# A change to a kernel

A Trainium2 kernel in Tile for eight cores. Each change is traced through the code before it is run; then its result is given, and at the end why.

## The inputs

From the reference program:

~~~python
kernel_name = 'mk_macaron_d2_jaxref_r8_35ed95'
~~~

The reference program's inputs, by name, type and shape, before any split over the cores:

~~~text
L0_attn_x: bfloat16 [8, 256, 256]
L0_attn_w_qkv: bfloat16 [256, 768]
L0_attn_w_proj: bfloat16 [256, 256]
L0_ffn_w1: bfloat16 [1024, 256]
L0_ffn_b1: bfloat16 [1024]
L0_ffn_w2: bfloat16 [256, 1024]
L0_ffn_b2: bfloat16 [256]
L1_attn_w_qkv: bfloat16 [256, 768]
L1_attn_w_g: bfloat16 [256, 256]
L1_attn_w_proj: bfloat16 [256, 256]
L1_attn_gn_weight: bfloat16 [256]
L1_attn_gn_bias: bfloat16 [256]
L1_ffn_gate_w: bfloat16 [626, 256]
L1_ffn_gate_b: bfloat16 [626]
L1_ffn_vector_pool: bfloat16 [625, 33, 256]
~~~

## The kernel

This version passes the check below.

~~~python
import numpy as np
import ml_dtypes
import concourse.bass as bass
from concourse import mybir
from concourse.replica_groups import CoreAddress, get_dma_mask_from_physical, logical_to_physical_core_id
F32 = mybir.dt.float32
BF16 = mybir.dt.bfloat16
U32 = mybir.dt.uint32
ALU = mybir.AluOpType
ACTF = mybir.ActivationFunctionType
AX = mybir.AxisListType
PSUM = bass.MemoryType.PSUM
LN_EPS = 1e-5
def input_shard_spec():
    return {"L0_attn_x": (("core_a", "core_b", "hbm"), None, None)}
def _rope_tables():
    p = np.arange(128)
    d = p % 16
    freq = 1.0 / 10000.0 ** ((d // 2) * 2 / 16.0)
    ang = freq[:, None] * np.arange(256)[None, :]
    sign = np.where(d % 2 == 0, -1.0, 1.0)[:, None]
    return np.stack([np.cos(ang), np.sin(ang) * sign], 1).astype(np.float32)
def _ret_tables():
    f = np.arange(256)
    i2 = (f // 2) * 2
    t = np.arange(256)
    freq = 1.0 / 10000.0 ** (i2 / 256.0)
    scale = ((i2 + 0.4 * 256) / (1.4 * 256))[:, None] ** (t[None, :] / 512.0)
    ang = freq[:, None] * t[None, :]
    sign = np.where(f % 2 == 0, -1.0, 1.0)[:, None]
    gam = (1.0 - 2.0 ** (-5.0 - (f // 16)))[:, None]
    cos, sin = np.cos(ang) * scale, np.sin(ang) * scale * sign
    dq, dk = gam ** t[None, :] * 0.25, gam ** (-t[None, :])
    tab = np.stack([cos * dq, sin * dq, cos * dk, sin * dk])
    tab = tab.reshape(4, 2, 128, 256).transpose(2, 0, 1, 3)
    return np.ascontiguousarray(tab).astype(np.float32)
def _bf_consts():
    p = np.arange(128)
    ident = np.eye(128)
    ones = np.ones((128, 128))
    pair = np.zeros((128, 512))
    for r in range(4):
        pair[r, r * 128:(r + 1) * 128] = 1.0
    causal = (p[:, None] <= p[None, :]).astype(np.float64)
    bd = (p[:, None] // 16 == p[None, :] // 16).astype(np.float64)
    return np.concatenate([ident, ones, pair, causal, bd], 1).astype(ml_dtypes.bfloat16)
def _f_consts():
    p = np.arange(128)
    c = np.zeros((128, 7), np.float32)
    c[:, 0] = p % 32 < 16
    c[:, 1] = p % 32 >= 16
    c[:, 2] = p % 32 == 16
    c[:, 3] = p % 32 == 0
    c[:, 4] = LN_EPS
    c[:, 5] = -0.5
    c[:, 6] = 0.5
    return c
def kernel(tc, ins, outs):
    nc = tc.nc
    out = outs[0]
    x_in = ins["L0_attn_x"]
    rope_d = nc.inline_tensor(_rope_tables(), name="rope_tab")
    ret_d = nc.inline_tensor(_ret_tables(), name="ret_tab")
    cb_d = nc.inline_tensor(_bf_consts(), name="bf_consts")
    cf_d = nc.inline_tensor(_f_consts(), name="f_consts")
    with (
        tc.sbuf_pool(name="const", bufs=1) as cp,
        tc.sbuf_pool(name="work", bufs=1) as wp,
        tc.sbuf_pool(name="rot", bufs=3) as rp,
        tc.sbuf_pool(name="probs", bufs=4) as rp4,
        tc.tile_pool(name="psum", bufs=1, space=PSUM) as psum,
    ):
        pa = tc.alloc_tile_pool(name="psum_a", bufs=1, space=PSUM)
        pin = tc.keep_in_program_order
        def table(f):
            tc.keep_in_program_order(nc.scalar.preload_act_table(f))
        def bank(pool, tag, dt=F32):
            return pool.tile([128, 512 if dt == F32 else 1024], dt, name=tag, tag=tag)
        wz = cp.tile([128, 512], BF16, name="wz")
        nc.vector.memset(wz[:], 0.0)
        b1r = cp.tile([128, 2, 128], BF16, name="b1r")
        nc.vector.memset(b1r[:], 0.0)
        rows = cp.tile([128, 256], BF16, name="rows")
        nc.vector.memset(rows[:], 0.0)
        gb2 = cp.tile([128, 626], BF16, name="gb2")
        nc.vector.memset(gb2[:], 0.0)
        msT = [cp.tile([128, 128], BF16, name=f"msT{b}") for b in range(2)]
        for b in range(2):
            nc.vector.memset(msT[b][:], 0.0)
        w1r = cp.tile([128, 2, 1024], BF16, name="w1r")
        xb = cp.tile([128, 2, 256], BF16, name="xb")
        cb = cp.tile([128, 1024], BF16, name="cb")
        cf = cp.tile([128, 7], F32, name="cf")
        w2n = cp.tile([128, 2, 1024], BF16, name="w2n")
        w1 = ins["L0_ffn_w1"]
        nc.sync.dma_start_transpose(out=w1r[:, 0], in_=w1[:, 0:128])
        nc.sync.dma_start_transpose(out=w1r[:, 1], in_=w1[:, 128:256])
        nc.scalar.dma_start(out=xb[:], in_=x_in[0].rearrange("(b p) f -> p b f", p=128))
        table(ACTF.Gelu)
        nc.sync.dma_start(out=cf[:], in_=cf_d[:, :])
        nc.sync.dma_start(out=w2n[:], in_=ins["L0_ffn_w2"].rearrange("(c p) f -> p c f", p=128))
        nc.sync.dma_start(out=cb[:, 0:128], in_=cb_d[:, 0:128])
        nc.sync.dma_start(out=b1r[0:4], in_=ins["L0_ffn_b1"].rearrange("(k r q) -> r k q", r=4, q=128))
        nc.sync.dma_start(out=cb[:, 128:768], in_=cb_d[:, 128:768])
        nc.sync.dma_start(out=rows[0:1, 0:256], in_=ins["L0_ffn_b2"].rearrange("(o n) -> o n", o=1))
        wqkv = cp.tile([128, 2, 768], BF16, name="wqkv")
        nc.sync.dma_start(out=wqkv[:], in_=ins["L0_attn_w_qkv"].rearrange("(c p) f -> p c f", p=128))
        rope = cp.tile([128, 2, 256], F32, name="rope")
        nc.sync.dma_start(out=rope[:], in_=rope_d[:, :, :])
        wpr = cp.tile([128, 2, 256], BF16, name="wpr")
        nc.sync.dma_start(out=wpr[:], in_=ins["L0_attn_w_proj"].rearrange("(c p) f -> p c f", p=128))
        rqkv = cp.tile([128, 2, 768], BF16, name="rqkv")
        nc.sync.dma_start(out=rqkv[:], in_=ins["L1_attn_w_qkv"].rearrange("(c p) f -> p c f", p=128))
        nc.sync.dma_start(out=gb2[1:2, :], in_=ins["L1_ffn_gate_b"].rearrange("(o n) -> o n", o=1))
        gT = cp.tile([128, 2, 640], BF16, name="gT")
        gwn = cp.tile([2, 256], BF16, name="gwn")
        gw = ins["L1_ffn_gate_w"]
        for c in range(2):
            nc.sync.dma_start_transpose(out=gT[:, c, 0:624], in_=gw[0:624, c * 128:(c + 1) * 128])
        nc.sync.dma_start(out=gwn[:], in_=gw[624:626])
        nc.sync.dma_start(out=cb[:, 768:1024], in_=cb_d[:, 768:1024])
        rtab = cp.tile([128, 4, 2, 256], F32, name="rtab")
        nc.sync.dma_start(out=rtab[:], in_=ret_d[:, :, :, :])
        wg = cp.tile([128, 2, 256], BF16, name="wg")
        nc.sync.dma_start(out=wg[:], in_=ins["L1_attn_w_g"].rearrange("(c p) f -> p c f", p=128))
        rpr = cp.tile([128, 2, 256], BF16, name="rpr")
        nc.sync.dma_start(out=rpr[:], in_=ins["L1_attn_w_proj"].rearrange("(c p) f -> p c f", p=128))
        gnb = cp.tile([128, 2, 256], BF16, name="gnb")
        nc.sync.dma_start(out=gnb[:, 0], in_=ins["L1_attn_gn_weight"][:].partition_broadcast(128))
        nc.sync.dma_start(out=gnb[:, 1], in_=ins["L1_attn_gn_bias"][:].partition_broadcast(128))
        ident, ones, pair = cb[:, 0:128], cb[:, 128:256], cb[:, 256:768]
        causal, bdm = cb[:, 768:896], cb[:, 896:1024]
        every = [cp.tile([128, 8, 256], BF16, name=f"every{b}") for b in range(2)]
        for b in range(2):
            nc.vector.memset(every[b][:], 0.0)
        onesf = cp.tile([128, 128], F32, name="onesf")
        nc.gpsimd.memset(onesf[:], 1.0)
        v = wp.tile([128, 2, 16, 17], BF16, name="v")
        nc.gpsimd.memset(v[:], 1.0)
        msp = wp.tile([128, 8, 2, 128], BF16, name="msp")
        nc.gpsimd.memset(msp[:], 0.0)
        def warm(ps, n):
            for _ in range(n):
                tc.keep_in_program_order(nc.tensor.matmul(ps[:, 0:512], wz[:, 0:128], wz[:], start=True, stop=True))
        x = [cp.tile([128, 256], F32, name=f"x{b}") for b in range(2)]
        def ln_rstd(xt, sqrt):
            st = rp.tile([128, 6], F32, name="bnst", tag="bnst")
            mv = rp.tile([128, 2], F32, name="bnmv", tag="bnmv")
            rs = rp.tile([128, 1], F32, name="bnrs", tag="bnrs")
            nc.vector.bn_stats(st[:], xt)
            nc.vector.bn_aggr(mv[:], st[:])
            if sqrt:
                nc.scalar.activation(rs[:], mv[:, 1:2], ACTF.Sqrt, bias=cf[:, 4:5])
                nc.vector.reciprocal(rs[:], rs[:])
            else:
                nc.vector.tensor_scalar(rs[:], mv[:, 1:2], LN_EPS, None, ALU.add)
                nc.gpsimd.tensor_tensor(rs[:], rs[:], cf[:, 5:6], ALU.pow)
            return mv, rs
        def ln_norm(xt, mv, rs, name, b):
            xn = wp.tile([128, 256], BF16, name=f"{name}n{b}")
            t = nc.vector.tensor_scalar(xn[:], xt, mv[:, 0:1], rs[:], ALU.subtract, ALU.mult)
            if name == "at":
                pin(t)
            return xn
        def transposed(xn, dst, ps, pinned=False):
            for c in range(2):
                t = nc.tensor.transpose(ps[:, c * 128:(c + 1) * 128], xn[:, c * 128:(c + 1) * 128], ident)
                if pinned:
                    pin(t)
            t = nc.scalar.copy(dst, ps[:, 0:256].rearrange("p (c t) -> p c t", c=2))
            if pinned:
                pin(t)
        def scales(part, n, name, ps):
            for k in range(n):
                pin(nc.tensor.matmul(ps[:, 0:1], onesf[:], part[:, k:k + 1], start=k == 0, stop=k == n - 1))
            inv = wp.tile([128, 1], F32, name=name + "inv")
            nc.vector.tensor_scalar(inv[:], ps[:, 0:1], 1.0 / 262144.0, 1e-8, ALU.mult, ALU.max)
            nc.vector.reciprocal(inv[:], inv[:])
            return inv
        xs = [xb[:, b] for b in range(2)]
        ws = bank(psum, "s0")
        warm(ws, 9)
        st1 = [ln_rstd(xs[b], False) for b in range(2)]
        p1 = wp.tile([128, 3], F32, name="p1")
        j1 = wp.tile([128, 1024], BF16, name="j1")
        nc.scalar.activation(j1[:], w1r[:, 0], ACTF.Abs, accum_out=p1[:, 0:1])
        nc.vector.tensor_reduce(p1[:, 1:2], w1r[:, 1, 0:512], AX.X, ALU.add, apply_absolute_value=True)
        nc.scalar.activation(j1[:, 0:512], w1r[:, 1, 512:1024], ACTF.Abs, accum_out=p1[:, 2:3])
        inv1 = scales(p1, 3, "w1", bank(psum, "s1"))
        warm(ws, 5)
        f1n = [ln_norm(xs[b], *st1[b], "f1", b) for b in range(2)]
        f1T = [wp.tile([128, 2, 128], BF16, name=f"f1T{b}") for b in range(2)]
        p2 = wp.tile([128, 2], F32, name="p2")
        nc.scalar.activation(j1[:], w2n[:, 0], ACTF.Abs, accum_out=p2[:, 0:1])
        for b in range(2):
            transposed(f1n[b][:], f1T[b][:], bank(psum, f"s{b}", BF16), True)
        warm(bank(pa, "t5"), 3)
        q1 = wp.tile([128, 2, 1024], BF16, name="q1")
        w1T = cp.tile([128, 2, 1024], BF16, name="w1T")
        for h in range(2):
            hs = slice(h * 512, (h + 1) * 512)
            pin(nc.vector.tensor_scalar(q1[:, :, hs], w1r[:, :, hs], inv1[:], 192.0, ALU.mult, ALU.add))
            nc.vector.tensor_scalar(q1[:, :, hs], q1[:, :, hs], 192.0, 1.0, ALU.subtract, ALU.min)
            nc.vector.tensor_scalar(w1T[:, :, hs], q1[:, :, hs], -1.0, None, ALU.max)
        def mm1(o, xT, h):
            pin(nc.tensor.matmul(o, b1r[:, h, :], pair, start=True, stop=False))
            for r in range(4):
                for c in range(2):
                    nc.tensor.matmul(o[:, r * 128:(r + 1) * 128], w1T[:, c, (4 * h + r) * 128:(4 * h + r + 1) * 128], xT[:, c, :], start=False, stop=r == 3 and c == 1)
        def gelu(hT, o, h):
            nc.scalar.activation(hT[:, 4 * h:4 * h + 4].rearrange("p j t -> p (j t)"), o, ACTF.Gelu)
        def mm2(hT, po):
            nc.tensor.matmul(po[:, 0:256], pair[:, 0:128], rows[:], start=True, stop=False)
            for j in range(8):
                nc.tensor.matmul(po[:, 0:256], hT[:, j, :], w2T[j // 2][:, j % 2, :], start=False, stop=j == 7)
        w2T = [cp.tile([128, 2, 256], BF16, name=f"w2T{i}") for i in range(4)]
        h1 = [wp.tile([128, 8, 128], BF16, name=f"f1h{b}") for b in range(2)]
        pin(nc.scalar.activation(j1[:], w2n[:, 1], ACTF.Abs, accum_out=p2[:, 1:2]))
        for h in range(2):
            for b in range(2):
                hp = bank(pa, f"t{2 * h + b}")
                mm1(hp[:], f1T[b], h)
                gelu(h1[b], hp[:], h)
            if h == 0:
                inv2 = scales(p2, 2, "w2", bank(psum, "s1"))
        q2 = wp.tile([128, 2, 1024], BF16, name="q2")
        for h in range(2):
            hs = slice(h * 512, (h + 1) * 512)
            nc.vector.tensor_scalar(q2[:, :, hs], w2n[:, :, hs], inv2[:], 192.0, ALU.mult, ALU.add)
            nc.vector.tensor_scalar(q2[:, :, hs], q2[:, :, hs], 193.0, 191.0, ALU.min, ALU.max)
            ps = bank(pa, f"t{4 + h}", BF16)
            for j in range(4):
                for c in range(2):
                    jj = 4 * h + j
                    nc.tensor.transpose(ps[:, j * 256 + c * 128:j * 256 + (c + 1) * 128], q2[:, c, jj * 128:(jj + 1) * 128], ident)
            o = [w2T[2 * h + i][:].rearrange("p j e -> p (j e)") for i in range(2)]
            nc.vector.tensor_scalar(o[0], ps[:, 0:512], 192.0, None, ALU.subtract)
            nc.scalar.activation(o[1], ps[:, 512:1024], ACTF.Copy, bias=-192.0)
        def swapped(w, name):
            wsw = cp.tile([128, 2, 512], BF16, name=name)
            sv = w[:, :, 0:512].rearrange("p c (i two) -> p c i two", two=2)
            dv = wsw[:].rearrange("p c (i two) -> p c i two", two=2)
            pin(nc.gpsimd.tensor_copy(dv[:, :, :, 0], sv[:, :, :, 1]))
            pin(nc.gpsimd.tensor_copy(dv[:, :, :, 1], sv[:, :, :, 0]))
            return wsw
        wsw = swapped(wqkv, "wsw")
        for b in range(2):
            po = bank(psum, f"s{b}")
            mm2(h1[b], po)
            nc.vector.scalar_tensor_tensor(x[b][:], po[:, 0:256], 0.5, xs[b], ALU.mult, ALU.add)
        table(ACTF.Exp)
        atT = wp.tile([128, 2, 256], BF16, name="atT")
        rot = [[bank(pa, f"t{c * 4 + i}") for i in range(2)] for c in range(2)]
        warm(rot[0][0], 8)
        sta = [ln_rstd(x[b][:], False) for b in range(2)]
        for b in range(2):
            xn = ln_norm(x[b][:], *sta[b], "at", b)
            transposed(xn[:], atT[:, :, b * 128:(b + 1) * 128], bank(psum, f"s{b}", BF16))
        q = wp.tile([128, 2, 256], BF16, name="atq")
        k = wp.tile([128, 2, 256], BF16, name="atk")
        qm = wp.tile([128, 2, 2, 256], BF16, name="atqm")
        km = wp.tile([128, 2, 2, 256], BF16, name="atkm")
        for c in range(2):
            for i, m in ((1, 2 + c), (0, c)):
                for a, ww in enumerate((wqkv, wsw)):
                    o = rot[c][i][:, a * 256:(a + 1) * 256]
                    for e in range(2):
                        nc.tensor.matmul(o, ww[:, e, m * 128:(m + 1) * 128], atT[:, e, :], start=e == 0, stop=e == 1)
        vps = bank(psum, "s0")
        for b in range(2):
            for e in range(2):
                nc.tensor.matmul(vps[:, b * 256:(b + 1) * 256], atT[:, e, b * 128:(b + 1) * 128], wqkv[:, e, 512:768], start=e == 0, stop=e == 1)
        def rotate(c, pick):
            for i, r in ((i, (q, k)[i]) for i in pick):
                add = nc.gpsimd if c == 1 or i == 1 else nc.vector
                t1 = rp.tile([128, 2, 256], F32, name="rot", tag="rot")
                nc.vector.tensor_tensor(t1[:].rearrange("p a t -> p (a t)"), rot[c][i][:], rope[:].rearrange("p a t -> p (a t)"), ALU.mult)
                add.tensor_tensor(r[:, c], t1[:, 0], t1[:, 1], ALU.add)
                masked(c, i)
        def masked(c, i, late=False):
            r = (q, k)[i]
            if c == 0 or late:
                for par in range(2):
                    if i == 0:
                        nc.vector.tensor_scalar(qm[:, par, c], r[:, c], cf[:, par:par + 1], None, ALU.mult)
                    else:
                        nc.scalar.activation(km[:, par, c], r[:, c], ACTF.Identity, scale=cf[:, par:par + 1], bias=cf[:, 2 + par:3 + par])
        units = [(c, b, half) for c in range(2) for b in range(2) for half in range(2)]
        on = [wp.tile([128, 2, 128], BF16, name=f"on{b}") for b in range(2)]
        ops, qxs, Ps = {}, {}, {}
        ring = {"S": 0, "T": 3}
        def take(name, lo):
            i = ring[name]
            ring[name] = lo + (i - lo + 1) % 3
            return bank(pa, f"t{i}")
        def s_matmul(n, S, gi, par):
            c, b, half = units[n]
            g = 2 * half + gi
            r = slice(32 * g, 32 * g + 32)
            nc.tensor.matmul(S[gi][:, par * 256:(par + 1) * 256], qm[r, par, c, b * 128:(b + 1) * 128], k[r, c, :], start=True, stop=True, tile_position=(32 * g, 0))
        def st_matmul(n, ST, gi, i):
            c, b, half = units[n]
            g = 2 * half + gi
            r = slice(32 * g, 32 * g + 32)
            par, sb = i // 2, i % 2
            nc.tensor.matmul(ST[gi][:, i * 128:(i + 1) * 128], km[r, par, c, sb * 128:(sb + 1) * 128], qxs[n][r, par, :], start=True, stop=True, tile_position=(32 * g, 0))
        def scores(ns, nt, fill=0):
            S = [take("S", 0), take("S", 0)] if ns is not None else None
            ST = [take("T", 3), take("T", 3)] if nt is not None else None
            if ST:
                warm(ST[0], fill)
            for i in range(4):
                if S and i % 2 == 0:
                    for gi in range(2):
                        s_matmul(ns, S, gi, i // 2)
                if ST:
                    for gi in range(2):
                        st_matmul(nt, ST, gi, i)
            if S:
                for gi in range(2):
                    c0 = 32 * (2 * units[ns][2] + gi)
                    dst = msp[:, ns].rearrange("p r e -> p (r e)")[:, c0 + 16:c0 + 16 + 112 + 1:112]
                    nc.vector.tensor_reduce(dst, S[gi][:].rearrange("p (r s) -> p r s", r=2), AX.X, ALU.max, negate=True)
            if ST:
                P = rp4.tile([128, 8, 128], BF16, name="P", tag="P")
                for gi in range(2):
                    nc.scalar.activation(P[:, gi * 4:(gi + 1) * 4].rearrange("p g t -> p (g t)"), ST[gi][:], ACTF.Exp, scale=0.25)
                Ps[nt] = P
        def shift(n):
            c, b, half = units[n]
            rs = slice(64 * half, 64 * half + 64)
            mps = bank(psum, "s1", BF16)
            for par in range(2):
                nc.tensor.transpose(mps[:, par * 128:(par + 1) * 128], msp[:, n, par], ident)
            mT = rp.tile([128, 2, 128], BF16, name="mT", tag="mT")
            nc.scalar.copy(mT[rs].rearrange("p r t -> p (r t)"), mps[rs, 0:256])
            qx = rp.tile([128, 2, 128], BF16, name="qx", tag="qx")
            nc.gpsimd.tensor_tensor(qx[rs], qm[rs, :, c, b * 128:(b + 1) * 128], mT[rs], ALU.add)
            qxs[n] = qx
        def values(n):
            c, b, half = units[n]
            if b == 0 and half == 0:
                ops[c] = bank(psum, "s0")
            ov = ops[c][:, b * 136:(b + 1) * 136].rearrange("p (h e) -> p h e", e=17)
            for g in range(4):
                for sb in range(2):
                    nc.tensor.matmul(ov[:, 4 * half + g, :], Ps[n][:, g * 2 + sb, :], v[:, sb, 8 * c + 4 * half + g, :], start=sb == 0, stop=sb == 1)
            if half == 1:
                ri = rp.tile([128, 8], F32, name="ri", tag="ri")
                nc.vector.reciprocal(ri[:], ov[:, :, 16])
                nc.vector.tensor_tensor(on[b][:, c].rearrange("p (h d) -> p h d", d=16), ov[:, :, 0:16], ri[:].unsqueeze(2).broadcast_to([128, 8, 16]), ALU.mult)
        rotate(0, (1, 0))
        nc.scalar.copy(v[:, :, :, 0:16], vps[:].rearrange("p (b h d) -> p b h d", b=2, d=16))
        wt = bank(pa, "t3")
        warm(wt, 2)
        rotate(1, (0,))
        scores(0, None)
        warm(wt, 3)
        scores(1, None)
        warm(wt, 2)
        pb = None
        def two(b):
            return pb.tile([128, 1024], F32, name=f"big{b}", tag=f"big{b}")
        def spare(b):
            return bank(pb, f"m{b}")
        gnh = cp.tile([128, 2, 256], F32, name="gnh")
        wvc = cp.tile([128, 2, 16, 16], BF16, name="wvc")
        vm = wp.tile([128, 2, 16], F32, name="vm")
        wv4 = rqkv[:, :, 512:768].rearrange("p c (h d) -> p c h d", d=16)
        pool_rows = ins["L1_ffn_vector_pool"].rearrange("v l h -> (v l) h")
        mine = [cp.tile([128, 256], BF16, name=f"mine{b}") for b in range(2)]
        state = {}
        parts = ((0, 114), (114, 626))
        def ln_T(name, b, keep, sqrt=False, n=2):
            if "ps" not in keep:
                keep["ps"] = two(b)
            mv, rs = ln_rstd(x[b][:], sqrt)
            warm(spare(b), n)
            yield
            xn = ln_norm(x[b][:], mv, rs, name, b)
            yield
            xT = wp.tile([128, 2, 128], BF16, name=f"{name}T{b}")
            transposed(xn[:], xT[:], bank(psum, f"s{1 - b}", BF16))
            keep["xT"], keep["xn"] = xT, xn
            yield
        def project(on_b, w, name, b):
            oT = wp.tile([128, 2, 128], BF16, name=f"{name}oT{b}")
            transposed(on_b, oT[:], bank(psum, f"s{1 - b}", BF16))
            yield
            ps = bank(psum, f"s{1 - b}")
            for c in range(2):
                nc.tensor.matmul(ps[:, 0:256], oT[:, c, :], w[:, c, :], start=c == 0, stop=c == 1)
            if b == 1:
                G = two(1)
                for lo, hi in reversed(parts):
                    for c in range(2):
                        pin(nc.tensor.matmul(G[0:1, 398 + lo:398 + hi], ones[:, 0:1], gT[:, c, lo:hi], start=c == 0, stop=c == 1))
                nc.scalar.mul(gb2[0:1, :], G[0:1, 398:1024], -1.0)
            nc.vector.tensor_tensor(x[b][:], ps[:, 0:256], x[b][:], ALU.add)
            yield
        def gate(name, b, dst, sqrt, ps, update):
            xr = wp.tile([128, 256], BF16, name=f"{name}r{b}")
            st = rp.tile([128, 6], F32, name="bnst", tag="bnst")
            mv = rp.tile([128, 2], F32, name="gmv", tag="gmv")
            rs = rp.tile([128, 1], F32, name="grs", tag="grs")
            ms = rp.tile([128, 2], BF16, name="gms", tag="gms")
            update(xr[:])
            if sqrt:
                pin(update(x[b][:]))
            nc.vector.bn_stats(st[:], xr[:])
            nc.vector.bn_aggr(mv[:], st[:])
            if sqrt:
                nc.scalar.activation(ms[:, 1:2], mv[:, 1:2], ACTF.Sqrt, bias=cf[:, 4:5])
            else:
                nc.vector.tensor_scalar(rs[:], mv[:, 1:2], LN_EPS, None, ALU.add)
                nc.gpsimd.tensor_tensor(ms[:, 1:2], rs[:], cf[:, 6:7], ALU.pow)
                nc.gpsimd.tensor_tensor(rs[:], rs[:], cf[:, 5:6], ALU.pow)
            t = nc.vector.tensor_copy(ms[:, 0:1], mv[:, 0:1])
            if sqrt:
                pin(t)
            mn = rp.tile([128, 1], F32, name="gmn", tag="gmn")
            state["mean"] = nc.vector.tensor_scalar(mn[:], mv[:, 0:1], -1.0, None, ALU.mult).ins
            yield
            xT = wp.tile([128, 2, 128], BF16, name=f"{name}T{b}")
            if sqrt and b == 1:
                with tc.issue_after(state["deviation"]):
                    transposed(xr[:], xT[:], bank(pb, f"m{b}", BF16))
            else:
                transposed(xr[:], xT[:], bank(pb, f"m{b}", BF16))
            if not sqrt:
                update(x[b][:])
            mp = bank(pb, f"m{b}", BF16)
            def scored(lo, hi):
                for c in range(2):
                    t = nc.tensor.matmul(ps[:, 398 + lo:398 + hi], xT[:, c, :], gT[:, c, lo:hi], start=c == 0, stop=False)
                    pin(t)
            def deviation():
                state["deviation"] = pin(nc.tensor.transpose(mp[0:2, 0:128], ms[:], ident)).ins
                pin(nc.scalar.copy(msT[b][0:2, :], mp[0:2, 0:128]))
            if sqrt:
                scored(*parts[0])
                if b == 1:
                    deviation()
                scored(*parts[1])
                if b == 0:
                    deviation()
                nc.scalar.activation(rs[:], mv[:, 1:2], ACTF.Sqrt, bias=cf[:, 4:5])
            yield
            if sqrt:
                nc.vector.reciprocal(rs[:], rs[:])
            else:
                if b == 0:
                    deviation()
                scored(*parts[0])
                if b == 1:
                    deviation()
                scored(*parts[1])
            for (lo, hi) in parts:
                nc.tensor.matmul(ps[:, 398 + lo:398 + hi], msT[b][:], gb2[:, lo:hi], start=False, stop=True)
            xn = wp.tile([128, 256], BF16, name=f"{name}n{b}")
            nm = rp.tile([128, 1], F32, name="gnm", tag="gnm")
            nc.gpsimd.tensor_tensor(nm[:], mn[:], rs[:], ALU.mult)
            pin(nc.scalar.activation(xn[:], x[b][:], ACTF.Identity, scale=rs[:], bias=nm[:]))
            mx = rp.tile([128, 8], F32, name="mx", tag="mx")
            ix = rp.tile([128, 8], U32, name="ix", tag="ix")
            row = rp.tile([128, 1], U32, name="row", tag="row")
            with tc.issue_after(state["row" if b else "mean"]):
                nc.vector.max(mx[:], ps[:, 398:1024])
            pin(nc.vector.max_index(ix[:], mx[:], ps[:, 398:1024]))
            state["row"] = pin(nc.vector.tensor_scalar(row[:], ix[:, 0:1], 33.0, 16.0, ALU.mult, ALU.add)).ins
            nc.gpsimd.indirect_dma_start(
                out=xn[:], out_offset=None, in_=pool_rows,
                in_offset=bass.IndirectOffsetOnAxis(ap=row[:], axis=0),
                bounds_check=625 * 33 - 1, oob_is_err=False)
            if name == "g1" and b == 1:
                warm(spare(b), 10)
            yield "gathering " + name
            nc.vector.scalar_tensor_tensor(dst, xn[:], 0.5, x[b][:], ALU.mult, ALU.add)
            yield
        def block(b):
            kp = {}
            yield from project(on[b][:].rearrange("p c f -> p (c f)"), wpr, "at", b)
            for i, _ in enumerate(ln_T("f2", b, kp, False, 0)):
                if (b, i) == (1, 1):
                    pin(nc.vector.tensor_reduce(vm[:], wv4, AX.X, ALU.add))
                    pin(nc.vector.tensor_scalar(vm[:], vm[:], 1.0 / 16.0, None, ALU.mult))
                    pin(nc.vector.tensor_tensor(wvc[:], wv4, vm[:].unsqueeze(3).broadcast_to([128, 2, 16, 16]), ALU.subtract))
                yield
            hT = wp.tile([128, 8, 128], BF16, name=f"f2h{b}")
            for h in range(2):
                hp = kp["ps"][:, 0:512] if h == 0 else bank(pb, f"m{b}")[:]
                mm1(hp, kp["xT"], h)
                gelu(hT, hp, h)
            yield
            po = bank(psum, f"s{1 - b}")
            mm2(hT, po)
            yield from gate("g1", b, x[b][:], False, two(b), lambda o: nc.vector.scalar_tensor_tensor(o, po[:, 0:256], 0.5, x[b][:], ALU.mult, ALU.add))
            kp = {}
            yield from ln_T("rt", b, kp, False, 1)
            xT = kp["xT"]
            ts = slice(b * 128, (b + 1) * 128)
            A = [bank(psum, f"s{1 - b}"), kp["ps"]]
            for i in range(2):
                for a, ww in enumerate((rqkv, rsw)):
                    for c in range(2):
                        o = A[i][:, a * 256 + c * 128:a * 256 + (c + 1) * 128]
                        for e in range(2):
                            pin(nc.tensor.matmul(o, ww[:, e, (2 * i + c) * 128:(2 * i + c + 1) * 128], xT[:, e, :], start=e == 0, stop=e == 1))
            vg = bank(pb, f"m{b}")
            for e in range(2):
                nc.tensor.matmul(vg[:, 256:512], xT[:, e, :], wg[:, e, :], start=e == 0, stop=e == 1)
            for e in range(2):
                nc.tensor.matmul(vg[:, 0:256], xT[:, e, :], wvc[:, e].rearrange("p h d -> p (h d)"), start=e == 0, stop=e == 1)
            yield
            qk = []
            rqm = wp.tile([128, 2, 2, 128], BF16, name=f"rqm{b}")
            gs = wp.tile([128, 256], F32, name=f"gs{b}")
            th = wp.tile([128, 256], F32, name=f"th{b}")
            rv = wp.tile([128, 256], BF16, name=f"rv{b}")
            pin(nc.scalar.copy(rv[:], vg[:, 0:256]))
            pin(nc.scalar.activation(th[:], vg[:, 256:512], ACTF.Tanh, scale=0.5))
            for i in range(2):
                t1 = rp.tile([128, 2, 256], BF16, name="rrot", tag="rrot")
                r = wp.tile([128, 2, 128], BF16, name=f"rqk{i}{b}")
                pin(nc.vector.tensor_tensor(t1[:].rearrange("p a (c t) -> p a c t", c=2), A[i][:, 0:512].rearrange("p (a c t) -> p a c t", a=2, c=2), rtab[:, 2 * i:2 * i + 2, :, ts], ALU.mult))
                pin(nc.vector.tensor_tensor(r[:].rearrange("p c t -> p (c t)"), t1[:, 0], t1[:, 1], ALU.add))
                qk.append(r)
                if i == 0 and b == 0:
                    for par in range(2):
                        pin(nc.scalar.activation(rqm[:, par], r[:], ACTF.Identity, scale=cf[:, par:par + 1]))
            rq, rk = qk
            if b == 1:
                for par in range(2):
                    pin(nc.vector.tensor_scalar(rqm[:, par], rq[:], cf[:, par:par + 1], None, ALU.mult))
            pin(nc.scalar.copy(gs[:], vg[:, 256:512]))
            yield
            sil = wp.tile([128, 256], F32, name=f"sil{b}")
            SS = two(b)
            Ss = [SS[:, 0:512], SS[:, 512:1024], bank(psum, f"s{1 - b}")[:], bank(pb, f"m{b}")[:]]
            P = wp.tile([128, 4, 4, 128], BF16, name=f"RP{b}")
            Pc = wp.tile([128, 2, 4, 128], BF16, name=f"RC{b}")
            for g2 in (1, 0):
                for c in range(2):
                    for par in range(2):
                        for g in (2 * g2, 2 * g2 + 1):
                            r = slice(32 * g, 32 * g + 32)
                            n = c * 2 + par
                            nc.tensor.matmul(Ss[g][:, n * 128:(n + 1) * 128], rk[r, c, :], rqm[r, par, c, :], start=True, stop=True, tile_position=(32 * g, 0))
            yield
            cm = causal.unsqueeze(1)
            if b == 0:
                warm(bank(psum, "s0"), 4)
            for g in (3, 2):
                pin(nc.scalar.copy(Pc[:, g - 2].rearrange("p n t -> p (n t)"), Ss[g]))
            if b == 0:
                nc.gpsimd.tensor_tensor(P[:, 3], Pc[:, 1], cm.broadcast_to([128, 4, 128]), ALU.mult)
            pin(nc.vector.tensor_tensor(P[:, 0:2].rearrange("p g n t -> p (g n) t"), SS[:].rearrange("p (r t) -> p r t", r=8), cm.broadcast_to([128, 8, 128]), ALU.mult))
            for g in ((2,) if b == 0 else (3, 2)):
                pin(nc.vector.tensor_tensor(P[:, g], Pc[:, g - 2], cm.broadcast_to([128, 4, 128]), ALU.mult))
            nc.vector.scalar_tensor_tensor(sil[:], th[:], 1.0, gs[:], ALU.add, ALU.mult)
            sa = wp.tile([128, 256], F32, name=f"sa{b}")
            sbt = wp.tile([128, 256], BF16, name=f"sbt{b}")
            R = two(b)
            if b == 0:
                state["R"] = R
            if b == 0:
                kps = bank(pb, "m0", BF16)
                for c in range(2):
                    nc.tensor.transpose(kps[:, c * 128:(c + 1) * 128], rk[:, c, :], ident)
                kn = wp.tile([128, 256], BF16, name="kn")
                pin(nc.scalar.copy(kn[:], kps[:, 0:256]))
                sps = bank(pb, "m0")
                for c in range(2):
                    nc.tensor.matmul(sps[:, c * 128:(c + 1) * 128], kn[:, c * 128:(c + 1) * 128], rv[:, c * 128:(c + 1) * 128], start=True, stop=True)
                sc = wp.tile([128, 2, 128], BF16, name="sc")
                pin(nc.scalar.copy(sc[:].rearrange("p c f -> p (c f)"), sps[:, 0:256]))
            t = nc.gpsimd.tensor_tensor(sbt[:], sil[:], gnh[:, 1], ALU.mult)
            if b == 1:
                pin(t)
            nc.gpsimd.tensor_tensor(sa[:], sil[:], gnh[:, 0], ALU.mult)
            if b == 0:
                sbd = wp.tile([128, 2, 128], BF16, name="sbd")
                pin(nc.gpsimd.tensor_tensor(sbd[:], sc[:], bdm.unsqueeze(1).broadcast_to([128, 2, 128]), ALU.mult))
                state["s"] = sbd
            yield
            yp = bank(psum, f"s{1 - b}")
            for c in range(2):
                for r8 in range(8):
                    h = 8 * c + r8
                    g, par = r8 // 2, r8 % 2
                    o = yp[:, h * 16:(h + 1) * 16]
                    if b == 1:
                        nc.tensor.matmul(o, rq[:, c, :], state["s"][:, c, r8 * 16:(r8 + 1) * 16], start=True, stop=False)
                    last = nc.tensor.matmul(o, P[:, g, c * 2 + par, :], rv[:, h * 16:(h + 1) * 16], start=b == 0, stop=True)
            if b == 1:
                warm(state["R"][:, 512:1024], 2)
            yield
            sbT = wp.tile([128, 2, 128], BF16, name=f"sbT{b}")
            def bias_T():
                transposed(sbt, sbT[:], bank(pb, f"m{b}", BF16), True)
            if b == 0:
                bias_T()
                warm(R[:, 512:1024], 3)
            sq = rp.tile([128, 256], F32, name="sq", tag="sq")
            pin(nc.scalar.activation(sq[:], yp[:, 0:256], ACTF.Square))
            if b == 0:
                table(ACTF.Sqrt)
            var = rp.tile([128, 16], F32, name="var", tag="var")
            nc.vector.tensor_reduce(var[:], sq[:].rearrange("p (h d) -> p h d", d=16), AX.X, ALU.add)
            nc.scalar.activation(var[:], var[:], ACTF.Sqrt, bias=cf[:, 4:5], scale=1.0 / 16.0)
            if b == 1:
                bias_T()
            for c in range(2):
                nc.tensor.matmul(R[:, 0:256], sbT[:, c, :], rpr[:, c, :], start=c == 0, stop=False)
            yield
            nc.vector.reciprocal(var[:], var[:])
            u = rp.tile([128, 256], F32, name="u", tag="u")
            nc.vector.tensor_tensor(u[:].rearrange("p (h d) -> p h d", d=16), yp[:, 0:256].rearrange("p (h d) -> p h d", d=16), var[:].unsqueeze(2).broadcast_to([128, 16, 16]), ALU.mult)
            gat = wp.tile([128, 256], BF16, name=f"gat{b}")
            nc.vector.tensor_tensor(gat[:], u[:], sa[:], ALU.mult)
            yield
            gT_ = wp.tile([128, 2, 128], BF16, name=f"gatT{b}")
            transposed(gat, gT_[:], bank(psum, f"s{1 - b}", BF16))
            if b == 0:
                warm(R[:, 512:1024], 2)
            yield
            for c in range(2):
                nc.tensor.matmul(R[:, 0:256], gT_[:, c, :], rpr[:, c, :], start=False, stop=c == 1)
            if b == 0:
                warm(R[:, 512:1024], 1)
            yield from gate("g2", b, mine[b][:], True, R, lambda o: nc.vector.tensor_tensor(o, R[:, 0:256], x[b][:], ALU.add))
        gens = [block(0), block(1)]
        for n in range(1, 12):
            if n - 1 < 8:
                shift(n - 1)
            if n == 9:
                rsw = swapped(rqkv, "rsw")
                pin(nc.gpsimd.tensor_scalar(gnh[:], gnb[:], 0.5, None, ALU.mult))
            if n == 1:
                warm(wt, 3)
            if n - 4 >= 0:
                values(n - 4)
            if n < 10:
                scores(n + 1 if n + 1 < 8 else None, n - 2 if n >= 2 else None, 2 if n < 8 else 1)
            else:
                next(gens[0])
                warm(bank(pa, "t0"), 2)
            if n == 1:
                masked(1, 0, True)
                rotate(1, (1,))
            if n == 2:
                masked(1, 1, True)
        pa.release()
        pb = tc.alloc_tile_pool(name="psum_b", bufs=1, space=PSUM, reuse_waits="tile")
        next(gens[1])
        table(ACTF.Gelu)
        gps = bank(pb, "m0", BF16)
        for c in range(2):
            nc.tensor.transpose(gps[:, c * 2:(c + 1) * 2], gwn[:, c * 128:(c + 1) * 128], ident[0:2, 0:2])
        nc.vector.tensor_copy(gT[:, :, 624:626], gps[:, 0:4].rearrange("p (c n) -> p c n", c=2))
        at = [None, None]
        while at[1] != "gathering g2":
            for b in range(2):
                if at[b] != "gathering g2" and (at[0], b) != ("gathering g1", 0):
                    at[b] = next(gens[b])
                if b == 1 and at[b] == "gathering g1":
                    at[0] = next(gens[0])
        rows_out = out.rearrange("r (b p) f -> p b r f", p=128)
        with tc.collective(replica_groups=[list(range(8))], shared_outs=[every[0][:], every[1][:]], sems=2) as cc:
            for b in range(2):
                for _ in gens[b]:
                    pass
                pin(nc.scalar.dma_start(out=rows_out[:, b, 0], in_=mine[b][:]))
                if b == 1:
                    pin(nc.scalar.dma_start(out=rows_out[:, 0, 1:8], in_=every[0][:, 1:8]))
                for arm in tc.SwitchCoreId([mybir.EngineType.Pool], n=128):
                    rank = arm.logical % 8
                    phys = [logical_to_physical_core_id(arm.logical - rank + r, arm.node_id_4) for r in range(8)]
                    if rank == 0:
                        cc.wait_entry_barrier(synchronizes=[every[b][:]])
                        n = sum(bin(get_dma_mask_from_physical(phys[r], phys[0])).count("1") for r in range(1, 8))
                        cc.wait_inc(cc.sems[b], n, acquire=[every[b][:]])
                    else:
                        to = CoreAddress.from_physical(phys[0])
                        cc.remote_dma(
                            every[b][:, rank], mine[b][:], remote_sem=cc.sems[b], pid=to.pnc, routing_id=to.rid,
                            dma_engine_mask=get_dma_mask_from_physical(phys[rank], phys[0]))
                if b == 1:
                    nc.sync.dma_start(out=rows_out[:, 1, 1:8], in_=every[1][:, 1:8])
        pb.release()
~~~

## The check

Each version is built for the chip and then run in the instruction-level simulator with its race detector on. The run must end, and the outputs must be finite and agree with the reference within bounds. A version can fail by a data race, a semaphore race, a deadlock, NaN or inf, wrong values, a read of memory that it has not written, or a refusal by the build. The simulator fills memory that was never written with NaN and refuses most reads of bytes that still belong to an earlier tile. Tile gives a tile its slot at its first write; tiles of one tag take their slots in the order in which the code first writes them, while other ready work may be reordered; a deadlock over slots is found when the kernel is built.

## Change 1, to the kernel above

~~~diff
--- before.py
+++ after.py
@@ -153,8 +153,7 @@
                 nc.scalar.activation(rs[:], mv[:, 1:2], ACTF.Sqrt, bias=cf[:, 4:5])
                 nc.vector.reciprocal(rs[:], rs[:])
             else:
-                nc.vector.tensor_scalar(rs[:], mv[:, 1:2], LN_EPS, None, ALU.add)
-                nc.gpsimd.tensor_tensor(rs[:], rs[:], cf[:, 5:6], ALU.pow)
+                nc.gpsimd.tensor_scalar(rs[:], mv[:, 1:2], LN_EPS, -0.5, ALU.add, ALU.pow)
             return mv, rs
         def ln_norm(xt, mv, rs, name, b):
             xn = wp.tile([128, 256], BF16, name=f"{name}n{b}")
@@ -412,9 +411,8 @@
             if sqrt:
                 nc.scalar.activation(ms[:, 1:2], mv[:, 1:2], ACTF.Sqrt, bias=cf[:, 4:5])
             else:
-                nc.vector.tensor_scalar(rs[:], mv[:, 1:2], LN_EPS, None, ALU.add)
-                nc.gpsimd.tensor_tensor(ms[:, 1:2], rs[:], cf[:, 6:7], ALU.pow)
-                nc.gpsimd.tensor_tensor(rs[:], rs[:], cf[:, 5:6], ALU.pow)
+                nc.gpsimd.tensor_scalar(ms[:, 1:2], mv[:, 1:2], LN_EPS, 0.5, ALU.add, ALU.pow)
+                nc.gpsimd.tensor_scalar(rs[:], mv[:, 1:2], LN_EPS, -0.5, ALU.add, ALU.pow)
             t = nc.vector.tensor_copy(ms[:, 0:1], mv[:, 0:1])
             if sqrt:
                 pin(t)
~~~

### Trace

1. The diff has two hunks.
- Hunk 1, `ln_rstd`, branch `sqrt=False`: a Vector `tensor_scalar` add and a GpSimd `tensor_tensor` pow with `cf[:, 5:6]` become one GpSimd `tensor_scalar(rs[:], mv[:, 1:2], LN_EPS, -0.5, ALU.add, ALU.pow)`. It touches `rs` (tag `bnrs`, [128,1] F32) and `mv` (tag `bnmv`, [128,2] F32), both in pool `rot` with three slots.
- Hunk 2, `gate`, branch `sqrt=False`: a Vector add and two GpSimd pows become two GpSimd `tensor_scalar` ops. It touches `ms[:, 1:2]` (tag `gms`, BF16), `rs` (tag `grs`, F32) and `mv` (tag `gmv`, F32).
- No PSUM bank, explicit semaphore, shape or tag changes.

2. Operand legality in hunk 1. `mv` and `rs` come from `rp`, an SBUF pool, so the rule that GpSimd has no PSUM port is not touched. The element offset of `mv[:, 1:2]` is 4 bytes, a multiple of the F32 size. Both scalars are immediates. Does GpSimd take `tensor_scalar`? The kernel has `nc.gpsimd.tensor_scalar(gnh[:], gnb[:], 0.5, None, ALU.mult)`, which shows the instruction with one op and an immediate. Does GpSimd take `ALU.pow`? The removed line used it in `tensor_tensor` on that engine. The combination of two ops with pow second is new; the Trainium skill does not say that it is barred. A small doubt about the build remains.

3. Arithmetic in hunk 1. Old: rs = (var + 1e-5), then rs pow -0.5, where `c[:, 5] = -0.5`. New: (var + 1e-5) pow -0.5 in one instruction. Is the operand order the same? For `tensor_scalar`, the kernel uses `ALU.subtract` with `mv[:, 0:1]` in `ln_norm` as tensor minus scalar, so pow reads tensor to the scalar: base var + eps, exponent -0.5. The old `tensor_tensor` had in0 as base. The results match up to rounding. Variance is non-negative, so the base is at least 1e-5 and no NaN arises. A reversed order would be a different reading, but the subtract use fixes it.

4. Arithmetic in hunk 2. `ms[:, 1:2]` becomes (var + 1e-5)^0.5, with `c[:, 6] = 0.5` before; `rs` becomes (var + 1e-5)^-0.5. Output BF16 at element 1 sits at byte 2, aligned to 2 bytes; the old pow wrote the same BF16 column. The old order mattered: `rs` was read by the first pow before the second overwrote it. The new ops both read `mv` and share no output, so that hazard is gone.

5. Does every byte have a writer before its first read? `bn_aggr(mv[:], st[:])` writes both columns of `mv` ahead of the new ops in each function. In `gate`, `ms[:, 0:1]` is still written by `tensor_copy`, and `ms[:, 1:2]` by the new op; `deviation` then transposes the full `ms[:]`. `rs` is written before `nc.gpsimd.tensor_tensor(nm[:], mn[:], rs[:], ALU.mult)` and before the scale read. Nothing is left unwritten.

6. Ordering. The new read of `mv` by GpSimd follows a Vector write: a cross-engine dependency that Tile records from the tile access. For `nm`, GpSimd reads `rs` that GpSimd wrote one instruction before; [128,1] on the same partitions means each Q7 core reads its own partitions, and Tile supplies the wait anyway. No `tile_critical` encloses these lines.

7. Slots and deadlock. `bnrs` had its first write on Vector; now it is on GpSimd. Three slots, `st1` for two batches, `sta` for two, then the two block calls. For the third `ln_rstd`, a slot is free; for the fourth a slot, such as that of `st1[0]`, must be released by its reader `ln_norm(xs[0]...)`, placed much earlier in the code. `grs` has only four uses; the fourth reuses the first's slot after g1 of block 0 has finished its activation. Could the GpSimd queue be blocked in a cycle by pinned ops such as `pin(nc.gpsimd.tensor_copy(...))`? Those read weights from DMA, with no data dependency on `rs`. In the window n == 9, `swapped(rqkv, "rsw")` precedes the gates and by data depends on a DMA only. The later GpSimd pins (`t` for b == 1, `sbd`) come after g1 in the code and depend on earlier results, so no backward wait forms.

8. Handles. `state["mean"]` is taken from the `mn` multiply, which is unchanged; `tc.issue_after(state[...])` uses Vector handles still on Vector. The removed Vector lines were not stored anywhere. `cf[:, 5:6]` and `cf[:, 6:7]` fall unused, while `cf` columns 0 to 4 are still read; an unread column harms nothing.

9. Weighing. No race, unwritten read or cycle was found. The riskiest new access is GpSimd reading `mv[:, 1:2]` straight after Vector's `bn_aggr`; `nc.vector.bn_aggr(mv[:], st[:])` writes it and Tile orders the pair. The remaining exposure is a build refusal of a fused add and pow on GpSimd. The forecast is a pass.

Verdict before the run: it passes the check (chance of passing: 84 in 100).

### Result

The version was refused by the build.

~~~text
AssertionError: tensor_scalar on nc.gpsimd: op0=add and op1=pow must each be one of bypass, add, subtract, mult, max, min, is_equal, is_gt, is_ge, is_le, is_lt, the Pool engine's TENSOR_SCALAR op set (neuron-cc: NCC_IXCG966 "Instruction engine check failed (Pool)"; a bit-vector op pair is a Vector-engine-only form there, NCC_IBIR766). not_equal and the bit-vector ops run on nc.vector.tensor_scalar; divide, pow, mod and abs_max on neither engine's tensor_scalar
~~~

## Trying a fix

The message refuses a `tensor_scalar` on `nc.gpsimd` with `op0=add` and `op1=pow`: `add` is in the listed Pool set, `pow` is not, and `nc.vector.tensor_scalar` lacks it too. The change wrote that pair three times: once in `ln_rstd`, and twice in `gate`, with exponents 0.5 and -0.5. The first call, `ln_rstd(xs[b], False)` in `st1`, already builds one. Step 2 doubted the pairing of two ops, but the fault is the form in which `pow` is used: the passing kernel had it in GpSimd `tensor_tensor`. The repair needs `pow` back in that form, with the exponent columns `cf[:, 5:6]` and `cf[:, 6:7]`, while the epsilon add stays on GpSimd as the change intended. Moving the pair to Vector would meet the same refusal. All three places are mended; in `gate`, one add serves both powers.

~~~diff
--- before.py
+++ after.py
@@ -154,5 +154,6 @@
                 nc.vector.reciprocal(rs[:], rs[:])
             else:
-                nc.gpsimd.tensor_scalar(rs[:], mv[:, 1:2], LN_EPS, -0.5, ALU.add, ALU.pow)
+                nc.gpsimd.tensor_scalar(rs[:], mv[:, 1:2], LN_EPS, None, ALU.add)
+                nc.gpsimd.tensor_tensor(rs[:], rs[:], cf[:, 5:6], ALU.pow)
             return mv, rs
         def ln_norm(xt, mv, rs, name, b):
@@ -412,6 +413,7 @@
                 nc.scalar.activation(ms[:, 1:2], mv[:, 1:2], ACTF.Sqrt, bias=cf[:, 4:5])
             else:
-                nc.gpsimd.tensor_scalar(ms[:, 1:2], mv[:, 1:2], LN_EPS, 0.5, ALU.add, ALU.pow)
-                nc.gpsimd.tensor_scalar(rs[:], mv[:, 1:2], LN_EPS, -0.5, ALU.add, ALU.pow)
+                nc.gpsimd.tensor_scalar(rs[:], mv[:, 1:2], LN_EPS, None, ALU.add)
+                nc.gpsimd.tensor_tensor(ms[:, 1:2], rs[:], cf[:, 6:7], ALU.pow)
+                nc.gpsimd.tensor_tensor(rs[:], rs[:], cf[:, 5:6], ALU.pow)
             t = nc.vector.tensor_copy(ms[:, 0:1], mv[:, 0:1])
             if sqrt:
~~~

Each GpSimd `tensor_scalar` now carries only `add` with an immediate, as the `gnh` line does with `mult`, and each `pow` stands as in the passing kernel. In `gate`, `ms` takes its power before `rs` is overwritten. Tile orders the in-place chain, all on the same partitions. No tile or slot is added. The small risk is that the moved add shifts the schedule among pinned GpSimd work; no backward wait is visible. Chance of passing: 94 in 100.

The patched version passed the check.

The run confirms that each `pow` in GpSimd `tensor_tensor` and each add in GpSimd `tensor_scalar` passes the check; the patched version was not run on a chip. The patch cures the fault and keeps the add off Vector. It gives up the fusion: two GpSimd instructions in `ln_rstd` and three in `gate`, where the change had one and two. The add could also have gone back to Vector. No run tested either hunk alone.

## Why change 1 failed

The deciding rule comes from the build's message: an engine's `tensor_scalar` has its own op set, and the power is outside it on both engines. Before the change, these lines were protected by their instruction form: a one-op add on Vector, then the power as a GpSimd `tensor_tensor` whose exponent is a tensor. The arithmetic of the fused form is not what was refused.

On a chip. The build refuses this version, so no program exists and nothing reaches a chip.

The trace in hindsight. Step 2 went wrong. It asked whether the operands were legal and answered from two separate lines: `nc.gpsimd.tensor_scalar(gnh[:], gnb[:], 0.5, None, ALU.mult)` shows the instruction with mult, and the removed `nc.gpsimd.tensor_tensor(rs[:], rs[:], cf[:, 5:6], ALU.pow)` shows pow in another instruction. It assumed that an op accepted by one instruction on an engine is accepted by another there, and kept only "a small doubt".

The printed code held a strong hint: `_f_consts` fills whole columns with -0.5 and 0.5, which the kernel reads only as `tensor_tensor` exponents, a roundabout form if an immediate were allowed. Step 8 noted that the two columns fall unused and called it harmless without asking why they existed. The patched version reads both again.

Step 7's list for `bnrs` is short: each block reaches `ln_rstd` twice, through `ln_T("f2", ...)` and `ln_T("rt", ...)`, so four calls follow `sta`, not two. Step 6 says that `rs` is written one GpSimd instruction before `nm` reads it; two `yield`s lie between, and GpSimd work of the other block is issued there. Step 8 says that `tc.issue_after(state[...])` uses Vector handles; `state["mean"]` and `state["row"]` are, but `state["deviation"]` is the handle of an `nc.tensor.transpose`, which the change leaves alone. None of these slips bears on the refusal. Step 9 named the refusal as the remaining exposure but ranked it low.

To carry over. When a change fuses ops into a `tensor_scalar`, on GpSimd or on Vector, check each op against that instruction's own op set on that engine: `pow` accepted in `tensor_tensor` says nothing about `tensor_scalar`. A constant column that exists only to feed an exponent as a tensor is a sign that the immediate form may be barred.
